# A change to a kernel

A Trainium2 kernel in raw Bass. Each change is traced through the code before it is run; then its result is given, and at the end why.

## The inputs

From the reference program:

~~~python
kernel_name = 'mk_xattn_seq_d4_seqx_r8_43d06f'
~~~

The reference program's inputs, by name, type and shape:

~~~text
x: float32 [32, 64, 256]
ctx_2048: float32 [32, 64, 256]
mask_Bx1xSxS2_ff0: float32 [32, 1, 64, 64]
mask_1x1xSxS2_fc1: float32 [1, 1, 64, 64]
mask_Bx1xSxS2_ff1: float32 [32, 1, 64, 64]
L0_xattn_ln1_scale: float32 [256]
L0_xattn_ln1_offset: float32 [256]
L0_xattn_wq1: float32 [256, 2048]
L0_xattn_bq1: float32 [2048]
L0_xattn_wk1: float32 [256, 2048]
L0_xattn_bk1: float32 [2048]
L0_xattn_wv1: float32 [256, 2048]
L0_xattn_bv1: float32 [2048]
L0_xattn_wo1: float32 [2048, 256]
L0_xattn_bo1: float32 [256]
L0_xattn_bias_k1: float32 [1, 1, 16, 128]
L0_xattn_bias_v1: float32 [1, 1, 16, 128]
L0_xattn_ln2_scale: float32 [256]
L0_xattn_ln2_offset: float32 [256]
L0_xattn_wq2: float32 [256, 2048]
L0_xattn_bq2: float32 [2048]
L0_xattn_wk2: float32 [256, 2048]
L0_xattn_bk2: float32 [2048]
L0_xattn_wv2: float32 [256, 2048]
L0_xattn_bv2: float32 [2048]
L0_xattn_wo2: float32 [2048, 256]
L0_xattn_bo2: float32 [256]
L0_xattn_bias_k2: float32 [1, 1, 16, 128]
L0_xattn_bias_v2: float32 [1, 1, 16, 128]
L0_xattn_ln_mlp_scale: float32 [256]
L0_xattn_ln_mlp_offset: float32 [256]
L0_xattn_w_fc1: float32 [256, 1024]
L0_xattn_b_fc1: float32 [1024]
L0_xattn_w_fc2: float32 [1024, 256]
L0_xattn_b_fc2: float32 [256]
L1_xattn_Wq: float32 [256, 256]
L1_xattn_bq: float32 [256]
L1_xattn_Wk: float32 [256, 64]
L1_xattn_bk: float32 [64]
L1_xattn_Wv: float32 [256, 64]
L1_xattn_bv: float32 [64]
L1_xattn_Wo: float32 [256, 256]
L1_xattn_bo: float32 [256]
L1_xattn_gamma: float32 [256]
L1_xattn_beta: float32 [256]
L2_xattn_Wn: float32 [64, 64]
L2_xattn_bn: float32 [64]
L2_xattn_Wm: float32 [64, 64]
L2_xattn_bm: float32 [64]
L2_xattn_Wl: float32 [64, 64]
L2_xattn_bl: float32 [64]
L2_xattn_Wo: float32 [64, 64]
L2_xattn_bo: float32 [64]
L3_xattn_ln1_s: float32 [256]
L3_xattn_ln1_b: float32 [256]
L3_xattn_w_qkv: float32 [256, 768]
L3_xattn_b_qkv: float32 [768]
L3_xattn_w_ao: float32 [256, 256]
L3_xattn_b_ao: float32 [256]
L3_xattn_ln2_s: float32 [256]
L3_xattn_ln2_b: float32 [256]
L3_xattn_w_q: float32 [256, 256]
L3_xattn_b_q: float32 [256]
L3_xattn_w_kv: float32 [256, 512]
L3_xattn_b_kv: float32 [512]
L3_xattn_w_co: float32 [256, 256]
L3_xattn_b_co: float32 [256]
L3_xattn_ln3_s: float32 [256]
L3_xattn_ln3_b: float32 [256]
L3_xattn_w1: float32 [256, 1024]
L3_xattn_b1: float32 [1024]
L3_xattn_w2: float32 [1024, 256]
L3_xattn_b2: float32 [256]
~~~

## The kernel

This version passes the check below. Parts that the changes do not touch are left out, as marked.

~~~python
from contextlib import ExitStack
import numpy as np
import concourse.bass as bass
from concourse import mybir
F32 = mybir.dt.float32
F32R = mybir.dt.float32r
ALU = mybir.AluOpType
ACT = mybir.ActivationFunctionType
AX = mybir.AxisListType.X
P = 128
BATCH, SEQ, D = 32, 64, 256
TOK = BATCH * SEQ
NT = TOK // P
GT = 4
NG = NT // GT
GN = GT * P
CH = D // P
HB = P // SEQ
CROSSED_CONTEXT = True
class Chip:
# ... lines 21 to 25 left out
        self.one = self.sb("one", [P, 1])
        self.ctx_moments = self.sb("ctx_moments", [P, NT, 2])
        self.x_stats = self.sb("x_stats", [P, NT, 6])
        self.x_moments = self.sb("x_moments", [P, NT, 2])
        self.ctx_inverse = self.sb("ctx_inverse", [P, NT])
        self.minus_half = self.sb("minus_half", [P, 1])
        self.ctx_hi = self.sb("ctx_hi", [P, CH, TOK], F32R)
        self.ctx_lo = self.sb("ctx_lo", [P, CH, TOK], F32R)
        self.h_hi = self.sb("h_hi", [P, CH, TOK], F32R)
        self.h_lo = self.sb("h_lo", [P, CH, TOK], F32R)
    def sb(self, name, shape, dtype=F32, stack=None):
        return (stack or self.stack).enter_context(self.nc.sbuf_tensor(name, shape, dtype))
    def ps(self, name, shape, stack):
        return stack.enter_context(self.nc.psum_tensor(name, shape, F32))
    def sem(self, name):
        self.stage_sems.append(self.nc.alloc_semaphore(name=name))
        return self.stage_sems[-1]
# ... lines 43 to 48 left out
def measure(chip, dve, t):
    return dve.bn_stats(tile_of(chip.x_stats, t), tile_of(chip.x, t))
# ... lines 51 to 67 left out
def columns(vector):
    return vector.rearrange("(c p) -> p c", p=P)
def load(chip):
    nc, I = chip.nc, chip.inputs
    with ExitStack() as stack:
        rows = chip.sb("ctx_rows", [P, NT, D], F32, stack)
        turned = [chip.ps(f"ctx_turned{g}", [P, CH, GN], stack) for g in range(NG)]
        whole = [chip.sb(f"ctx_whole{i}", [P, CH, GN], F32, stack) for i in range(2)]
        whole_done = chip.sem("ctx_whole_done")
# ... lines 77 to 85 left out
            def _(sp):
                for g in range(NG):
                    sp.dma_start(rows[:, g * GT:(g + 1) * GT, :],
                                 ctx_rows[:, g * GT:(g + 1) * GT, :]).then_inc(rows_in[g], 16)
                for g in range(NG):
                    sp.dma_start(chip.x[:, g * GT:(g + 1) * GT, :], x_rows[:, g * GT:(g + 1) * GT, :]).then_inc(x_in[g], 16)
            @block.gpsimd
            def _(pool):
                pool.memset(chip.one[:], 1.0)
                pool.memset(chip.minus_half[:], -0.5)
                pool.memset(chip.ident[:], 0.0).then_inc(ident_set, 1)
                pool.wait_ge(ident_set, 1)
                pool.affine_select(out=chip.ident[:], in_=chip.ident[:], compare_op=ALU.not_equal, fill=1.0,
                                   base=0, pattern=[[-1, P]], channel_multiplier=1).then_inc(ident_set, 1)
                for g in range(NG):
                    for c in range(CH):
                        pool.wait_ge(whole_done, CH * g + c + 1)
                        pool.tensor_tensor(chip.ctx_lo[:, c, g * GN:(g + 1) * GN], whole[g % 2][:, c, :],
                                           chip.ctx_hi[:, c, g * GN:(g + 1) * GN].bitcast(F32), ALU.subtract).then_inc(lo_done, 1)
            @block.tensor
            def _(pe):
                pe.wait_ge(ident_set, 2)
                for g in range(NG):
                    pe.wait_ge(rows_in[g], 16)
                    for c in range(CH):
                        crossed = turned[g][:, c, :].rearrange("p (m b a k) -> p m a b k", b=HB, a=2, k=SEQ)
                        for j in range(GT):
                            last = pe.transpose(crossed[:, j // 2, j % 2, :, :],
                                                rows[:, g * GT + j, c * P:(c + 1) * P], chip.ident[:])
                        last.then_inc(ctx_turned, 1)
            @block.scalar
            def _(act):
                for g in range(NG):
                    for c in range(CH):
                        act.wait_ge(ctx_turned, CH * g + c + 1)
                        act.activation(chip.ctx_hi[:, c, g * GN:(g + 1) * GN], turned[g][:, c, :],
                                       ACT.Copy).then_inc(hi_done, 1)
                        if g >= 2:
                            act.wait_ge(lo_done, (g - 2) * CH + c + 1)
                        act.activation(whole[g % 2][:, c, :], turned[g][:, c, :], ACT.Copy).then_inc(whole_done, 1)
# ... lines 126 to 138 left out
def turn_input(chip, tag, scale=None, offset=None, beside=None, bare=False):
    nc = chip.nc
    scaled_norm = scale is not None
    norm = scaled_norm or bare
    beside = beside or {}
    with ExitStack() as stack:
        def sb(name, shape, dtype=F32):
            return chip.sb(f"{tag}_{name}", shape, dtype, stack)
        def sem(name):
            return chip.sem(f"{tag}_{name}")
        spread, inverse = sb("spread", [P, NT]), sb("inverse", [P, NT])
        rows = sb("rows", [P, NT, D]) if norm else chip.x
        TB = 3
        whole = [sb(f"whole{b}", [P, CH, GN]) for b in range(2)]
        gain = sb("gain", [P, 2, CH])
        turned = [chip.ps(f"{tag}_turned{b}", [P, CH, GN], stack) for b in range(TB)]
        gain_in, gathered, spread_done, inverse_done, rows_done, turned_done, hi_done, whole_done, lo_done = (
            sem(s) for s in ("gain_in", "gathered", "spread_done", "inverse_done", "rows_done", "turned_done",
                             "hi_done", "whole_done", "lo_done"))
        with nc.Block() as block:
            @block.sync
            def _(sp):
                if scaled_norm:
                    sp.dma_start(gain[:, 0, :], columns(scale), allow_slow_non_contiguous=True).then_inc(gain_in, 16)
                    sp.dma_start(gain[:, 1, :], columns(offset), allow_slow_non_contiguous=True).then_inc(gain_in, 16)
                if "sync" in beside:
                    beside["sync"](sp)
                if scaled_norm:
                    sp.wait_ge(gain_in, 32)
            @block.gpsimd
            def _(pool):
                if norm:
                    invert_spread(chip, pool, 1e-5, spread, inverse, gathered, spread_done, inverse_done)
                if "gpsimd" in beside:
                    beside["gpsimd"](pool)
# ... lines 174 to 207 left out
            def _(dve):
# ... lines 209 to 213 left out
                if norm:
                    gather_moments(chip, dve, gathered)
                    for t in range(NT):
                        if t % GT == 0:
                            dve.wait_ge(inverse_done, t // GT + 1)
                        dve.tensor_scalar(rows[:, t, :], chip.x[:, t, :], chip.x_moments[:, t, 0:1], inverse[:, t:t + 1],
                                          ALU.subtract, ALU.mult).then_inc(rows_done, 1)
                for g in range(NG):
# ... lines 222 to 235 stand in the diff
    SCALE = 1.0 / float(np.sqrt(np.float32(K)))
    I = chip.inputs
    wt = {k: I[f"L0_xattn_{k}{n}"] for k in ("wq", "wk", "wv", "wo", "bq", "bk", "bv", "bo", "bias_k", "bias_v")}
# ... lines 239 to 242 left out
    HP = 2
    ITEMS = HP * NG
    PASSES = H // HP
    with ExitStack() as keep:
# ... lines 247 to 267 left out
            def sb(name, shape, dtype=F32):
                return chip.sb(f"{tag}_{name}", shape, dtype, stack)
# ... lines 270 to 294 left out
            def tensor(pe):
                pe.wait_ge(rows_in, 80)
                for i in range(5):
                    last = pe.transpose(cols_ps[:, i, :], bias_rows[:, i, :], chip.ident[0:H, 0:H])
                last.then_inc(cols_turned, 1)
# ... lines 300 to 312 left out
        with ExitStack() as stack:
            def sb(name, shape, dtype=F32):
                return chip.sb(f"{tag}_{name}", shape, dtype, stack)
            def split(name, shape):
                return sb(name + "_hi", shape, F32R), sb(name + "_lo", shape, F32R)
# ... lines 318 to 360 left out
            with nc.Block() as block:
# ... lines 362 to 552 left out
                def _(dve):
# ... lines 554 to 556 left out
                    def slots(i, j, this, mid, prev):
# ... lines 558 to 608 left out
                        if prev and p == HP - 1:
                            rows, _ = tiles(j - 2)
# ... lines 611 to 613 left out
                            dve.tensor_tensor(chip.x[:, rows, :], o_ps[:], chip.x[:, rows, :], ALU.add).then_inc(added, 1)
                            if not mid:
                                dve.wait_ge(added, PASSES * NG)
# ... lines 617 to 623 stand in the diff
    with ExitStack() as stack:
        def sb(name, shape, dtype=F32):
            return chip.sb(f"{tag}_{name}", shape, dtype, stack)
        def sem(name):
            return chip.sem(f"{tag}_{name}")
        if prepared:
            w1_hi, w1_lo, w2_hi, w2_lo, b1_cols, b2_row = prepared
        else:
            raw1, raw2 = sb("raw1", [P, CH, FC * P]), sb("raw2", [P, FC, D])
            w1_hi, w1_lo = sb("w1_hi", [P, CH, FC * P], F32R), sb("w1_lo", [P, CH, FC * P], F32R)
            w2_hi, w2_lo = sb("w2_hi", [P, FC, D], F32R), sb("w2_lo", [P, FC, D], F32R)
            b1_rows, b1_cols, b2_row = sb("b1_rows", [FC, P]), sb("b1_cols", [P, FC]), sb("b2_row", [P, D])
        b1_in, b2_in, w1_in, w2_in, b1_turned, b1_ready, w_hi_done, w_lo_done = (
            sem(s) for s in ("b1_in", "b2_in", "w1_in", "w2_in", "b1_turned", "b1_ready", "w_hi_done", "w_lo_done"))
        def prepare(before):
# ... lines 639 to 648 left out
            def tensor(pe):
                pe.wait_ge(b1_in, 16)
                pe.transpose(b1_ps[:], b1_rows[:], chip.ident[0:FC, 0:FC]).then_inc(b1_turned, 1)
            def vector(dve):
                dve.wait_ge(w_hi_done, 1)
                dve.tensor_tensor(w1_lo[:], raw1[:], w1_hi[:].bitcast(F32), ALU.subtract).then_inc(w_lo_done, 1)
                dve.wait_ge(b1_turned, 1)
                dve.tensor_copy(b1_cols[:], b1_ps[:]).then_inc(b1_ready, 1)
            turn_input(chip, f"{tag}h", scale, offset, dict(sync=sync, gpsimd=gpsimd, tensor=tensor, vector=vector))
        if not prepared:
            with ExitStack() as before:
                prepare(before)
        hidden = [sb(f"hidden{b}", [P, GN]) for b in range(2)]
# ... lines 662 to 667 stand in the diff
            sem(s) for s in ("b2_added", "hidden_made", "hidden_done", "hi_done", "lo_done", "used", "out_free"))
        with nc.Block() as block:
            @block.gpsimd
            def _(pool):
                if not prepared:
# ... lines 673 to 678 stand in the diff
                    tokens = slice(g * GN, (g + 1) * GN) if isinstance(g, int) else bass.ds(g * GN, GN)
                    if not (isinstance(g, int) and g == 0 and f < 2):
                        pe.wait_ge(hidden_done, g * FC + f - 1)
                    for c in range(CH):
                        last = product(pe, hidden_ps[f % 2][:], w1_hi[:, c, f * P:(f + 1) * P],
# ... lines 684 to 690 stand in the diff
                        elif more:
                            first(g + 1, f + LEAD - FC)
                        if f == 0:
                            if not prepared:
                                pe.wait_ge(w_lo_done, 2)
                            pe.wait_ge(out_free, g + 1)
                        pe.wait_ge(hi_done, g * FC + f + 1)
                        pe.wait_ge(lo_done, g * FC + f + 1)
                        for t in range(GT):
# ... lines 700 to 711 stand in the diff
                    again = not (isinstance(g, int) and g == 0 and f < 2)
                    act.wait_ge(hidden_made, g * FC + f + 1)
                    if again:
                        act.wait_ge(lo_done, g * FC + f - 1)
                    act.activation(hidden[f % 2][:], hidden_ps[f % 2][:], function,
                                   bias=b1_cols[:, f:f + 1]).then_inc(hidden_done, 1)
                    act.wait_ge(hidden_done, g * FC + f + 1)
# ... lines 719 to 730 left out
            def _(dve):
                def low(g, f):
                    dve.wait_ge(hi_done, g * FC + f + 1)
                    dve.tensor_tensor(hidden_lo[f % 2][:], hidden[f % 2][:], hidden_hi[f % 2][:].bitcast(F32),
                                      ALU.subtract).then_inc(lo_done, 1)
# ... lines 736 to 742 stand in the diff
                        low(g, f)
                def output(g):
                    dve.wait_ge(used, g * FC + FC)
                    rows = chip.x[:, g * GT:(g + 1) * GT, :] if isinstance(g, int) else chip.x[:, bass.ds(g * GT, GT), :]
                    dve.tensor_tensor(rows, out_ps[:, :, 0:D], rows, ALU.add).then_inc(out_free, 1)
                    dve.wait_ge(out_free, g + 2)
                dve.memset(idle[:], 0.0).then_inc(out_free, 1)
# ... lines 750 to 758 left out
                with dve.Fori(0, NG - 2) as g:
                    output(g)
                    lows(g + 1, g)
# ... lines 762 to 831 stand in the diff
    QB = D // P
    QS = 2 * QB
    PER = HALF // HD
    VC = kv_heads * HD
    KB = max(1, VC // P)
    CHUNK = 16
    CT = heads // CHUNK
    PH = len(phases)
    TILES = PH * NT
    CHUNKS = TILES * CT
    HW = HD + 1
    LAG = 3
# ... lines 844 to 848 left out
    NGS = PH * NG
    GS = GT * CT
# ... lines 851 to 856 left out
    def sem(name):
        return chip.sem(f"{tag}_{name}")
# ... lines 859 to 881 left out
    def normed_pair(s):
        t = added_tile(s - 1) if s > 0 else None
        return t // 2 if t is not None and t % 2 == 1 and (t < TILES - NT or following) else None
# ... lines 885 to 890 left out
    with ExitStack() as keep:
        def sb(name, shape, dtype=F32):
            return chip.sb(f"{tag}_{name}", shape, dtype, keep)
        def split(name, shape):
            return sb(name + "_hi", shape, F32R), sb(name + "_lo", shape, F32R)
# ... lines 896 to 903 stand in the diff
            ph["mask_bias"] = sb(f"mask_bias{i}", [P, ph["mask_tiles"], SEQ]) if multiply else None
        with ExitStack() as stack:
# ... lines 906 to 910 left out
            prepared = [phase_weights(chip, f"{tag}{i}", ph, stack, heads, kv_heads, score_scale, multiply, by_set, ordered)
                        for i, ph in enumerate(phases)]
# ... lines 913 to 918 stand in the diff
                pool.memset(side_mask[:], 1.0).then_inc(masks_made, 1)
                pool.wait_ge(masks_made, 1)
# ... lines 921 to 935 left out
            def tensor(pe):
                for p in prepared:
                    p["tensor"](pe)
# ... lines 939 to 948 left out
        kb = [sb(f"kb{b}", [P, KB, GT * HB, PER, SEQ]) for b in range(2)]
        score = [sb(f"score{b}", [P, CHUNK, SEQ]) for b in range(LAG)]
        top = [sb(f"top{b}", [P, CHUNK]) for b in range(LAG)]
        weight_t = sb("weight_t", [P, CHUNK // 2, P])
        inverse = sb("inverse", [P, heads])
# ... lines 954 to 960 stand in the diff
        out_ps = chip.ps(f"{tag}_out_ps", [P, 2, D], stack)
        banks = (bank_a, bank_b)
        q_made, k_made, q_taken, k_taken, parts_act, parts_dve, value_made, value_taken, bo_added = (
            sem(s) for s in ("q_made", "k_made", "q_taken", "k_taken", "parts_act", "parts_dve", "value_made", "value_taken", "bo_added"))
        scores_made, masked, biased, top_done, shifted, exp_done = (
            sem(s) for s in ("scores_made", "masked", "biased", "top_done", "shifted", "exp_done"))
        turned = [sem(f"turned{i}") for i in range(2)]
# ... lines 968 to 979 stand in the diff
            return len(FIRST_ACT) + g * PARTS
        def made_before(what, s):
            return (QB if what == "q" else KB) + sum(1 for i in range(s) if (j := job_of(i)) and j[0] == what)
# ... lines 983 to 987 left out
        def pair_columns(h, m):
            return h[:, :, m % (NT // 2) * 2 * P:(m % (NT // 2) + 1) * 2 * P]
        with nc.Block() as block:
            @block.sync
            def _(sp):
                if "sync" in extra:
                    extra["sync"](sp)
            @block.gpsimd
            def _(pool):
# ... lines 997 to 1001 left out
                def shift(s):
                    pool.wait_ge(top_done, s + 1)
                    pool.tensor_tensor(score[s % LAG][:], score[s % LAG][:], top[s % LAG][:].rearrange("p (h a) -> p h a", a=1)
                                       .to_broadcast([P, CHUNK, SEQ]), ALU.subtract).then_inc(shifted, 1)
                def bias(s):
                    ph, t = phases[s // CT // NT], s // CT % NT
                    mb = ph["mask_bias"][:, 0:1, :] if ph["mask_tiles"] == 1 else ph["mask_bias"][:, t:t + 1, :]
                    pool.wait_ge(masked, s + 1)
                    pool.tensor_tensor(score[s % LAG][:], score[s % LAG][:], mb.to_broadcast([P, CHUNK, SEQ]),
                                       ALU.add).then_inc(biased, 1)
                def spread_of_pair(m):
# ... lines 1013 to 1021 stand in the diff
                    if tile_start(s) is not None:
                        add_bias(tile_start(s))
                    if s < CHUNKS:
# ... lines 1025 to 1033 left out
            def _(pe):
# ... lines 1035 to 1053 left out
                def scores(s):
                    T = s // CT
# ... lines 1056 to 1089 left out
                def attend(c):
                    T = c // CT
# ... lines 1092 to 1115 left out
                def output(T):
                    wo = phases[T // NT]["w"]["o"]
                    pe.wait_ge(o_lo_done, T + 1)
                    for c in range(CH):
                        last = product(pe, out_ps[:, 1, :], o_t[0][:, c, :], o_t[1][:, c, :], wo[0][:, c, :], wo[1][:, c, :],
                                       start=c == 0, stop=c == CH - 1)
                    last.then_inc(out_made, 1)
# ... lines 1123 to 1137 left out
                for s in range(SLOTS):
# ... lines 1139 to 1155 left out
                    if job is not None:
                        if c >= 0:
                            pe.wait_ge(turned_taken[1], c + 1)
                        else:
                            pe.wait_ge(q_taken, made_before("q", s))
                            pe.wait_ge(k_taken, made_before("k", s))
                        project(bank_b, *job)
                    if 0 <= c < CHUNKS:
# ... lines 1164 to 1171 stand in the diff
                    bias_cols = phases[g // NG]["bias_cols"]
                    act.wait_ge(k_made, g * KB + x + 1)
                    act.activation(kc[:, x, :], src[:], ACT.Identity, bias=bias_cols[:, BK + x:BK + x + 1]).then_inc(k_taken, 1)
                def spread(m, g):
                    act.wait_ge(k_taken, g * KB + m // PER + 1)
                    out, in_, own = part(m, g, kc)
                    act.activation(out, in_, ACT.Copy, scale=own).then_inc(parts_act, 1)
# ... lines 1179 to 1185 left out
                def take_values(m):
                    act.wait_ge(value_made, m + 1)
                    at = 2 * m % VR * HB
                    for a in range(2):
                        src = bank_a[a * SEQ:(a + 1) * SEQ, 0:2 * VC].rearrange("p (n h j f) -> p j n h f", n=2, j=2, f=HD)
                        own = slice(at + a * HB, at + a * HB + 2) if phases[2 * m // NT]["crossed"] else slice(at + a, at + a + HB + 1, HB)
                        for j in range(2):
# ... lines 1193 to 1201 stand in the diff
                for x in range(KB):
                    take_keys(banks[x], x, 0)
                    for m in FIRST_ACT:
                        if m // PER == x:
# ... lines 1206 to 1211 stand in the diff
                    if done is not None:
                        take_rows(done)
                    if normed_pair(s) is not None:
                        take_normed(normed_pair(s))
                    parts, g = spread_of(s)
# ... lines 1217 to 1229 left out
            def _(dve):
# ... lines 1231 to 1265 left out
                def add_output(T):
                    t = T % NT
                    dve.wait_ge(bo_added, T + 1)
                    dve.wait_ge(out_made, T + 1)
                    dve.tensor_tensor(chip.x[:, t, :], out_ps[:, 1, :], chip.x[:, t, :], ALU.add).then_inc(out_added, 1)
                    dve.wait_ge(out_added, T + 1)
                    measure(chip, dve, t).then_inc(ln_measured, 1)
                def gather(m):
                    dve.wait_ge(ln_measured, 2 * m + 2)
# ... lines 1275 to 1292 stand in the diff
                        take_queries(banks[n % 2], x, 0)
                for m in FIRST_DVE:
                    dve.wait_ge(k_taken, m // PER + 1)
                    out, in_, own = part(m, 0, kc)
                    dve.tensor_scalar(out, in_, own, None, ALU.mult).then_inc(parts_dve, 1)
                for s in range(SLOTS):
                    done, job, added = ended_tile(s), job_of(s), added_tile(s)
                    if done is not None:
                        normalise(done)
                    if added is not None:
# ... lines 1303 to 1310 stand in the diff
                        rest_of_rows(done)
                    if not multiply and s < CHUNKS:
                        find_top(s)
# ... lines 1314 to 1321 left out
def phase_weights(chip, tag, ph, stack, heads, kv_heads, score_scale, multiply, by_set, ordered):
    HD = D // heads
    GROUPS = heads // kv_heads
    HALF = 64
    QB = D // P
    VC = kv_heads * HD
    KB = max(1, VC // P)
# ... lines 1329 to 1331 left out
    normed = ph["normed"] if ph["norm"] is not None else ""
    def sem(name):
        return chip.sem(f"{tag}_{name}")
# ... lines 1335 to 1343 left out
    gain = sbp("gain", [P, 2, CH])
# ... lines 1345 to 1347 left out
        sem(s) for s in ("raw_in", "mask_in", "bias_in", "bias_spread", "bias_turned", "bias_ready",
                         "mask_ready", "ordered_done", "w_hi_done", "w_lo_done"))
# ... lines 1350 to 1444 left out
    return dict(sync=sync, tensor=tensor, scalar=scalar, vector=vector)
# ... lines 1446 to 1448 left out
        def sb(name, shape):
            return chip.sb(f"{tag}_{name}", shape, F32, stack)
        spread, inverse, away = sb("spread", [P, NT]), sb("inverse", [P, NT]), sb("away", [P, NT])
        gain, shift = sb("gain", [P, D]), sb("shift", [P, D])
        rows = sb("rows", [P, NT, D])
        gain_in, shift_in, gathered, spread_done, inverse_done, away_done, rows_done, scaled, done = (
            chip.sem(f"{tag}_{s}") for s in ("gain_in", "shift_in", "gathered", "spread_done", "inverse_done", "away_done",
                                             "rows_done", "scaled", "done"))
# ... lines 1457 to 1461 left out
            def _(sp):
                sp.dma_start(gain[:], gamma.rearrange("(a n) -> a n", a=1).to_broadcast([P, D])).then_inc(gain_in, 16)
                sp.dma_start(shift[:], beta.rearrange("(a n) -> a n", a=1).to_broadcast([P, D])).then_inc(shift_in, 16)
                beside["sync"](sp)
            @block.gpsimd
            def _(pool):
                beside["gpsimd"](pool)
                invert_spread(chip, pool, 1e-6, spread, inverse, gathered, spread_done, inverse_done)
                pool.wait_ge(gain_in, 16)
                for g in range(NG):
                    pool.wait_ge(rows_done, g * GT + GT)
                    part = rows[:, g * GT:(g + 1) * GT, :]
                    pool.tensor_tensor(part, part, same_for_all(gain), ALU.mult).then_inc(scaled, 1)
            @block.scalar
            def _(act):
                for g in range(NG):
                    act.wait_ge(away_done, g + 1)
                    for j in range(GT):
                        t = g * GT + j
                        act.activation(rows[:, t, :], chip.x[:, t, :], ACT.Identity, bias=away[:, t:t + 1],
                                       scale=inverse[:, t:t + 1]).then_inc(rows_done, 1)
# ... lines 1483 to 1507 left out
def layer0_mlp(chip):
    I = chip.inputs
# ... lines 1510 to 1512 left out
def layer1(chip):
    I = {k[9:]: v for k, v in chip.inputs.items() if k.startswith("L1_xattn_")}
    phase = dict(q=(I["Wq"], I["bq"]), k=(I["Wk"], I["bk"]), v=(I["Wv"], I["bv"]), o=(I["Wo"], I["bo"]), norm=None,
                 source=(chip.ctx_hi, chip.ctx_lo), crossed=True, mask=chip.inputs["mask_Bx1xSxS2_ff0"])
# ... lines 1517 to 1523 stand in the diff
    (q, k, v), (k2, v2) = parts(I["w_qkv"], I["b_qkv"], 3), parts(I["w_kv"], I["b_kv"], 2)
    phases = [dict(q=q, k=k, v=v, o=(I["w_ao"], I["b_ao"]), norm=(I["ln1_s"], I["ln1_b"]), normed="qkv",
                   source=(chip.h_hi, chip.h_lo), crossed=False, mask=chip.inputs["mask_1x1xSxS2_fc1"]),
              dict(q=(I["w_q"], I["b_q"]), k=k2, v=v2, o=(I["w_co"], I["b_co"]), norm=(I["ln2_s"], I["ln2_b"]), normed="q",
# ... lines 1528 to 1538 stand in the diff
    NB = HB * CH
    tag = "l2"
    with ExitStack() as stack:
        def sb(name, shape):
            return chip.sb(f"{tag}_{name}", shape, F32, stack)
        def sem(name):
            return chip.sem(f"{tag}_{name}")
        context = sb("context", [P, NT, D])
        w_rows, w_cols = sb("w_rows", [P, 4, P]), sb("w_cols", [P, 4, P])
        bias = sb("bias", [P, 4])
# ... lines 1549 to 1565 left out
        normed = [sb(f"normed{b}", [P, 2, D]) for b in range(2)]
# ... lines 1567 to 1577 left out
        mo_ps, out_ps = chip.ps(f"{tag}_mo_ps", [P, 512], stack), chip.ps(f"{tag}_out_ps", [P, 512], stack)
        normed_done, conv_made, value_made, maps_done, value_done, score_made, top_done, exp_done, inv_done, weight_a, weight_b = (
            sem(s) for s in ("normed_done", "conv_made", "value_made", "maps_done", "value_done", "score_made",
                             "top_done", "exp_done", "inv_done", "weight_a", "weight_b"))
        turned_taken = [sem(f"turned_taken{b}") for b in range(HB)]
        turned, mo_made, mo_done, out_made, out_done = (
            sem(s) for s in ("turned", "mo_made", "mo_done", "out_made", "out_done"))
# ... lines 1585 to 1747 left out
def build(nc, inputs, out):
    with ExitStack() as stack:
        chip = Chip(nc, inputs, stack)
        load(chip)
# ... lines 1752 to 1759 stand in the diff
    from concourse.bass_utils import run_bass_kernel_spmd as _run
    nc = _bacc.Bacc("TRN2", target_bir_lowering=False, num_devices=1)
    arrays, aps = {}, {}
# ... lines 1763 to 1770 left out
~~~

## The check

Each version is built for the chip and then run in the instruction-level simulator with its race detector on. The run must end, and the outputs must be finite and agree with the reference within bounds. A version can fail by a data race, a semaphore race, a deadlock, NaN or inf, wrong values, a read of memory that it has not written, or a refusal by the build. The simulator fills memory that was never written with NaN and refuses most reads of bytes that still belong to an earlier tile.

## Change 1, to the kernel above

~~~diff
--- before.py
+++ after.py
@@ -222,14 +222,6 @@
                     if g == NG - 1 and "vector" in beside:
                         beside["vector"](dve)
                     rest(g)
-def store(chip, out):
-    rows = out.rearrange("b s d -> (b s) d").rearrange("(t p) d -> p t d", p=P)
-    stored = chip.sem("stored")
-    with chip.nc.Block() as block:
-        @block.sync
-        def _(sp):
-            sp.dma_start(rows, chip.x[:]).then_inc(stored, 16)
-            sp.wait_ge(stored, 16)
 def wide_attention(chip, tag, n):
     nc = chip.nc
     H, K = 16, 128
@@ -617,7 +609,7 @@
                                 for t in range(NT - GT, NT):
                                     measure(chip, dve, t)
                     passes(dve, slots)
-def dense_mlp(chip, tag, scale, offset, w1, b1, w2, b2, function, prepared=None):
+def dense_mlp(chip, tag, scale, offset, w1, b1, w2, b2, function, prepared=None, out=None):
     nc = chip.nc
     FC = w1.shape[1] // P
     LEAD = 2
@@ -662,6 +654,7 @@
         hidden_hi = [sb(f"hidden_hi{b}", [P, GN], F32R) for b in range(2)]
         hidden_lo = [sb(f"hidden_lo{b}", [P, GN], F32R) for b in range(2)]
         idle = sb("idle", [P, 1])
+        tile_made, tile_added, stored = sem("tile_made"), sem("tile_added"), sem("stored")
         hidden_ps = [chip.ps(f"{tag}_hidden_ps{b}", [P, GN], stack) for b in range(2)]
         out_ps = chip.ps(f"{tag}_out_ps", [P, GT, 512], stack)
         b2_added, hidden_made, hidden_done, hi_done, lo_done, used, out_free = (
@@ -673,6 +666,17 @@
                     pool.wait_ge(b2_in, 16)
                 pool.tensor_tensor(chip.x[:], chip.x[:], b2_row[:].rearrange("p (a n) -> p a n", a=1)
                                    .to_broadcast([P, NT, D]), ALU.add).then_inc(b2_added, 1)
+            @block.sync
+            def _(sp):
+                if out is not None:
+                    for g in range(NG - 1):
+                        own = slice(g * GT, (g + 1) * GT)
+                        sp.wait_ge(out_free, g + 2)
+                        sp.dma_start(out[:, own, :], chip.x[:, own, :]).then_inc(stored, 16)
+                    for j in range(GT):
+                        sp.wait_ge(tile_added, j + 1)
+                        sp.dma_start(out[:, NT - GT + j, :], chip.x[:, NT - GT + j, :]).then_inc(stored, 16)
+                    sp.wait_ge(stored, 16 * (NG - 1 + GT))
             @block.tensor
             def _(pe):
                 def first(g, f):
@@ -684,7 +688,7 @@
                                        w1_lo[:, c, f * P:(f + 1) * P], chip.h_hi[:, c, tokens],
                                        chip.h_lo[:, c, tokens], start=c == 0, stop=c == CH - 1)
                     last.then_inc(hidden_made, 1)
-                def group(g, more):
+                def group(g, more, by_tile=False):
                     for f in range(FC):
                         if f + LEAD < FC:
                             first(g, f + LEAD)
@@ -700,12 +704,14 @@
                             tok = slice(t * P, (t + 1) * P)
                             last = product(pe, out_ps[:, t, 0:D], hidden_hi[f % 2][:, tok], hidden_lo[f % 2][:, tok],
                                            w2_hi[:, f, :], w2_lo[:, f, :], start=f == 0, stop=f == FC - 1)
+                            if by_tile and f == FC - 1 and t < GT - 1:
+                                last.then_inc(tile_made, 1)
                         last.then_inc(used, 1)
                 for f in range(LEAD):
                     first(0, f)
                 with pe.Fori(0, NG - 1) as g:
                     group(g, True)
-                group(NG - 1, False)
+                group(NG - 1, False, out is not None)
             @block.scalar
             def _(act):
                 def chunk(g, f):
@@ -736,7 +742,7 @@
                 def lows(g, done=None):
                     for f in range(LEAD, FC):
                         low(g, f)
-                        if done is not None and f - LEAD < GT:
+                        if done is not None and out is None and f - LEAD < GT:
                             measure(chip, dve, done * GT + f - LEAD)
                 def lead(g):
                     for f in range(LEAD):
@@ -762,70 +768,95 @@
                     lead(g + 2)
                 output(NG - 2)
                 lows(NG - 1, NG - 2)
-                output(NG - 1)
-                for t in range(NT - GT, NT):
-                    measure(chip, dve, t)
-def mlp_weights(chip, tag, w1, b1, w2, b2, norm, keep, LAST):
+                if out is not None:
+                    for j in range(GT):
+                        if j < GT - 1:
+                            dve.wait_ge(tile_made, j + 1)
+                        else:
+                            dve.wait_ge(used, NG * FC)
+                        own = chip.x[:, NT - GT + j, :]
+                        dve.tensor_tensor(own, out_ps[:, j, 0:D], own, ALU.add).then_inc(tile_added, 1)
+                else:
+                    output(NG - 1)
+                    for t in range(NT - GT, NT):
+                        measure(chip, dve, t)
+def mlp_weights(chip, tag, w1, b1, w2, b2, norm, keep):
     FC = w1.shape[1] // P
-    def views(flat):
-        half = CH * FC * P
-        return (flat[:, 0:half].rearrange("p (c n) -> p c n", c=CH), flat[:, half:2 * half].rearrange("p (f n) -> p f n", f=FC))
-    (w1_hi, w2_hi), (w1_lo, w2_lo) = (views(t[:].rearrange("p c n -> p (c n)")) for t in (chip.ctx_hi, chip.ctx_lo))
+    PIECE = 512
+    HALVES = FC * P // PIECE
+    FIRST = 10
+    AFTER = (0, 0, 1, 1)
     def sb(name, shape):
         return chip.sb(f"{tag}_{name}", shape, F32, keep)
-    b1_row, b1_cols, b2_row, gain = sb("b1_row", [1, FC * P]), sb("b1_cols", [P, FC]), sb("b2_row", [P, D]), sb("gain", [P, 2, CH])
+    b1_cols, b2_row, gain = sb("b1_cols", [P, FC]), sb("b2_row", [P, D]), sb("gain", [P, 2, CH])
+    raw1 = sb("raw1", [P, PIECE])
+    found_in = chip.sem(f"{tag}_small_in")
+    def head_sync(sp):
+        for i in range(2):
+            sp.dma_start(gain[:, i, :], columns(norm[i]), allow_slow_non_contiguous=True).then_inc(found_in, 16)
+        sp.dma_start(b1_cols[:], b1.rearrange("(f p) -> p f", p=P), allow_slow_non_contiguous=True).then_inc(found_in, 16)
+        sp.dma_start(b2_row[:], b2.rearrange("(a n) -> a n", a=1).to_broadcast([P, D])).then_inc(found_in, 16)
+        sp.wait_ge(found_in, 64)
+    def parts(found):
+        w1_hi, w1_lo = (found["place"][:, i, :].rearrange("p (c n) -> p c n", c=CH) for i in range(2))
+        w2_hi, w2_lo = (t[:].rearrange("p c n -> p (c n)")[:, 0:FC * D].rearrange("p (f n) -> p f n", f=FC)
+                        for t in (chip.ctx_hi, chip.ctx_lo))
+        return w1_hi, w1_lo, w2_hi, w2_lo
     def beside(found):
-        small_in, w1_in, w2_in, w1_hi_done, w2_hi_done, w2_lo_done, b1_made, b1_ready = (
-            chip.sem(f"{tag}_{x}") for x in ("small_in", "w1_in", "w2_in", "w1_hi_done", "w2_hi_done", "w2_lo_done", "b1_made", "b1_ready"))
-        bank = found["bank"]
-        raw1, raw2 = views(found["spare"])
+        w1_in, w2_in, w1_hi_done, w1_lo_done, w2_hi_done, w2_lo_done = (
+            chip.sem(f"{tag}_{x}") for x in ("w1_in", "w2_in", "w1_hi_done", "w1_lo_done", "w2_hi_done", "w2_lo_done"))
+        w1_hi, w1_lo, w2_hi, w2_lo = parts(found)
+        raw2 = found["spare"].rearrange("p (f n) -> p f n", n=D)[:, 0:FC, :]
+        pieces = [(c, slice(h * PIECE, (h + 1) * PIECE)) for c in range(CH) for h in range(HALVES)]
+        quarter = FC // len(AFTER)
+        def piece_of(k):
+            i = (k + FIRST) // 2
+            return i if (k + FIRST) % 2 == 0 and 0 <= i < len(pieces) else None
         def sync(sp):
-            for i in range(2):
-                sp.dma_start(gain[:, i, :], columns(norm[i]), allow_slow_non_contiguous=True).then_inc(small_in, 16)
-            sp.dma_start(b1_row[:], b1.rearrange("(a n) -> a n", a=1)).then_inc(small_in, 16)
-            sp.dma_start(b2_row[:], b2.rearrange("(a n) -> a n", a=1).to_broadcast([P, D])).then_inc(small_in, 16)
-            for free, count in found["free"]:
+            for i, (c, cols) in enumerate(pieces):
+                if i > 0:
+                    sp.wait_ge(w1_lo_done, i)
+                sp.dma_start(raw1[:], w1[c * P:(c + 1) * P, cols]).then_inc(w1_in, 16)
+            for free, count in found["spare_free"]:
                 sp.wait_ge(free, count)
-            sp.dma_start(raw1, w1.rearrange("(c p) n -> p c n", p=P)).then_inc(w1_in, 16)
             sp.dma_start(raw2, w2.rearrange("(f p) n -> p f n", p=P)).then_inc(w2_in, 16)
-            sp.wait_ge(small_in, 64)
         def scalar(act, k):
-            if k == 0:
-                act.wait_ge(w1_in, 16)
-                act.wait_ge(small_in, 64)
-                for c in range(CH):
-                    last = act.activation(w1_hi[:, c, :], raw1[:, c, :], ACT.Copy, scale=gain[:, 0, c:c + 1])
-                last.then_inc(w1_hi_done, 1)
-            if k == 1:
-                act.wait_ge(w2_in, 16)
-                act.activation(w2_hi, raw2, ACT.Copy).then_inc(w2_hi_done, 1)
+            i = piece_of(k)
+            if i is not None:
+                c, cols = pieces[i]
+                if i == 0:
+                    for free, count in found["place_free"]:
+                        act.wait_ge(free, count)
+                act.wait_ge(w1_in, 16 * (i + 1))
+                act.activation(w1_hi[:, c, cols], raw1[:], ACT.Copy).then_inc(w1_hi_done, 1)
+            for n, after in enumerate(AFTER):
+                if k == after:
+                    if n == 0:
+                        act.wait_ge(w2_in, 16)
+                        for free, count in found["context_free"]:
+                            act.wait_ge(free, count)
+                    own = slice(n * quarter, (n + 1) * quarter)
+                    act.activation(w2_hi[:, own, :], raw2[:, own, :], ACT.Copy).then_inc(w2_hi_done, 1)
         def gpsimd(pool, k):
-            if k == 2:
-                pool.wait_ge(w2_hi_done, 1)
-                pool.tensor_tensor(w2_lo, raw2, w2_hi.bitcast(F32), ALU.subtract).then_inc(w2_lo_done, 1)
-        def tensor(pe, k):
-            if k == LAST:
-                pe.wait_ge(*found["bank_free"])
-                pe.wait_ge(w1_in, 16)
-                pe.wait_ge(small_in, 64)
-                for f in range(FC):
-                    own = slice(f * P, (f + 1) * P)
-                    pe.matmul(bank[:, f:f + 1], b1_row[0:1, own], chip.one[0:1, 0:1], start=True, stop=False)
-                    for c in range(CH):
-                        last = pe.matmul(bank[:, f:f + 1], raw1[:, c, own], gain[:, 1, c:c + 1], start=False, stop=c == CH - 1)
-                last.then_inc(b1_made, 1)
+            for n, after in enumerate(AFTER):
+                if k == after + 1:
+                    own = slice(n * quarter, (n + 1) * quarter)
+                    pool.wait_ge(w2_hi_done, n + 1)
+                    pool.tensor_tensor(w2_lo[:, own, :], raw2[:, own, :], w2_hi[:, own, :].bitcast(F32),
+                                       ALU.subtract).then_inc(w2_lo_done, 1)
         def vector(dve, k):
-            if k == LAST:
-                dve.wait_ge(b1_made, 1)
-                dve.tensor_copy(b1_cols[:], bank[:, 0:FC]).then_inc(b1_ready, 1)
-                dve.wait_ge(w1_hi_done, 1)
-                for c in range(CH):
-                    dve.scalar_tensor_tensor(w1_lo[:, c, :], raw1[:, c, :], gain[:, 0, c:c + 1], w1_hi[:, c, :].bitcast(F32),
-                                             ALU.mult, ALU.subtract)
-        return dict(sync=sync, scalar=scalar, gpsimd=gpsimd, tensor=tensor, vector=vector)
-    return beside, (w1_hi, w1_lo, w2_hi, w2_lo, b1_cols, b2_row)
-def narrow_attention(chip, tag, heads, kv_heads, phases, score_scale, multiply, before, beside=None, following=False):
+            i = piece_of(k)
+            if i is not None:
+                c, cols = pieces[i]
+                dve.wait_ge(w1_hi_done, i + 1)
+                dve.tensor_tensor(w1_lo[:, c, cols], raw1[:], w1_hi[:, c, cols].bitcast(F32), ALU.subtract).then_inc(w1_lo_done, 1)
+        return dict(sync=sync, scalar=scalar, gpsimd=gpsimd, vector=vector)
+    def finished(found):
+        return (*parts(found), b1_cols, b2_row)
+    return dict(head_sync=head_sync, beside=beside, finished=finished, gain=gain)
+def narrow_attention(chip, tag, heads, kv_heads, phases, score_scale, multiply, before, beside=None, place=None):
     nc = chip.nc
+    following = beside is not None
     HD = D // heads
     GROUPS = heads // kv_heads
     HALF = 64
@@ -896,8 +927,12 @@
         head_mask = sb("head_mask", [P, PER])
         vb = sb("vb", [P, VR * HB, kv_heads, HW])
         for i, ph in enumerate(phases):
-            ph["w"] = {"q": split(f"wq{i}", [P, CH, D]), "k": split(f"wk{i}", [P, CH, KB * P]),
-                       "v": split(f"wv{i}", [P, CH, VC]), "o": split(f"wo{i}", [P, CH, D])}
+            if i == 0 and place is not None:
+                four = place[:].rearrange("p i (k c n) -> p i k c n", k=4, c=CH)
+                ph["w"] = {k: (four[:, 0, x, :, :], four[:, 1, x, :, :]) for x, k in enumerate("qkvo")}
+            else:
+                ph["w"] = {"q": split(f"wq{i}", [P, CH, D]), "k": split(f"wk{i}", [P, CH, KB * P]),
+                           "v": split(f"wv{i}", [P, CH, VC]), "o": split(f"wo{i}", [P, CH, D])}
             ph["bias_cols"], ph["bo_row"] = sb(f"bias_cols{i}", [P, NV]), sb(f"bo_row{i}", [P, D])
             ph["mask_tiles"] = 1 if multiply and ph["mask"].shape[0] == 1 else NT
             ph["masks"] = sb(f"masks{i}", [P, ph["mask_tiles"], SEQ])
@@ -913,6 +948,8 @@
             def sync(sp):
                 for p in prepared:
                     p["sync"](sp)
+                if beside:
+                    beside["head_sync"](sp)
             def gpsimd(pool):
                 pool.memset(head_pick[:], 1.0)
                 pool.memset(vb[:], 0.0)
@@ -954,7 +991,7 @@
         rows = sb("rows", [P, D])
         o_t = split("o_t", [P, CH, P])
         normed = sb("normed", [P, 2, D])
-        ln_spread, ln_inverse = sb("ln_spread", [P, NT]), sb("ln_inverse", [P, NT])
+        ln_spread, ln_inverse, ln_away = sb("ln_spread", [P, NT]), sb("ln_inverse", [P, NT]), sb("ln_away", [P, NT])
         score_ps = [chip.ps(f"{tag}_score_ps{b}", [P, CHUNK, SEQ], stack) for b in range(2)]
         bank_a, bank_b = chip.ps(f"{tag}_turn_value_ps", [P, 512], stack), chip.ps(f"{tag}_turn_proj_ps", [P, 512], stack)
         attn_ps = chip.ps(f"{tag}_attn_ps", [P, 512], stack)
@@ -968,12 +1005,14 @@
         turned_taken = [sem(f"turned_taken{i}") for i in range(2)]
         attn_made, inverse_done, rows_done, rows_turned, o_hi_done, o_lo_done, out_made, out_added = (
             sem(s) for s in ("attn_made", "inverse_done", "rows_done", "rows_turned", "o_hi_done", "o_lo_done", "out_made", "out_added"))
-        ln_measured, ln_gathered, ln_spread_done, ln_inverse_done, normed_done, normed_turned, h_hi_done, h_lo_done = (
-            sem(s) for s in ("ln_measured", "ln_gathered", "ln_spread_done", "ln_inverse_done", "normed_done", "normed_turned",
+        whole_done = sem("whole_done")
+        ln_measured, ln_gathered, ln_spread_done, ln_inverse_done, ln_away_done, normed_done, normed_turned, h_hi_done, h_lo_done = (
+            sem(s) for s in ("ln_measured", "ln_gathered", "ln_spread_done", "ln_inverse_done", "ln_away_done", "normed_done", "normed_turned",
                              "h_hi_done", "h_lo_done"))
-        extra = beside(dict(bank=bank_b, bank_free=(turned_taken[1], CHUNKS), spare=kb[NGS % 2][:].rearrange("p k u h f -> p (k u h f)"),
-                            free=((value_made, TILES // 2), (k_made, NGS * KB), (q_made, NGS * QB), (scores_made, CHUNKS - GS)))) \
-            if beside else {}
+        found = dict(place=place, place_free=((out_made, NT),), spare=kb[NGS % 2][:].rearrange("p k u h f -> p (k u h f)"),
+                     spare_free=((scores_made, CHUNKS - GS),), context_free=((value_made, TILES // 2), (k_made, NGS * KB)))
+        extra = beside["beside"](found) if beside else {}
+        whole = sb("whole", [P, CH, 2 * P]) if beside else None
         FIRST_ACT = [m for m in range(PARTS) if m % 2 == 0]
         FIRST_DVE = [m for m in range(PARTS) if m % 2 == 1]
         def parts_by_act(g):
@@ -1013,9 +1052,13 @@
                     two = slice(m % (NT // 2) * 2, m % (NT // 2) * 2 + 2)
                     pool.wait_ge(ln_gathered, m + 1)
                     pool.tensor_scalar(ln_spread[:, two], chip.x_moments[:, two, 1], 1e-5, None, ALU.add).then_inc(ln_spread_done, 1)
-                    pool.wait_ge(ln_spread_done, m + 1)
+                    pool.wait_ge(ln_spread_done, 2 * m + 1)
                     pool.tensor_tensor(ln_inverse[:, two], ln_spread[:, two], chip.minus_half[:].to_broadcast([P, 2]),
                                        ALU.pow).then_inc(ln_inverse_done, 1)
+                    pool.wait_ge(ln_inverse_done, m + 1)
+                    pool.tensor_tensor(ln_spread[:, two], chip.x_moments[:, two, 0], ln_inverse[:, two], ALU.mult).then_inc(ln_spread_done, 1)
+                    pool.wait_ge(ln_spread_done, 2 * m + 2)
+                    pool.tensor_scalar(ln_away[:, two], ln_spread[:, two], -1.0, None, ALU.mult).then_inc(ln_away_done, 1)
                 for s in range(SLOTS):
                     if multiply and 0 <= s - 1 < CHUNKS:
                         shift(s - 1)
@@ -1164,8 +1207,6 @@
                         attend(c)
                     if done is not None:
                         output(done)
-                    if "tensor" in extra:
-                        extra["tensor"](pe, s - CHUNKS)
             @block.scalar
             def _(act):
                 def take_keys(src, x, g):
@@ -1193,9 +1234,26 @@
                             to = vb[j * SEQ:(j + 1) * SEQ, own, :, 0:HD].rearrange("p n (h j) f -> p j n h f", j=2)
                             last = act.activation(to[:, j, :, :, :], src[:, j, :, :, :], ACT.Copy)
                     last.then_inc(value_taken, 1)
+                def norm(m):
+                    act.wait_ge(ln_away_done, m + 1)
+                    if m > 0:
+                        act.wait_ge(normed_turned, m)
+                    for a in range(2):
+                        t = (2 * m + a) % NT
+                        last = act.activation(normed[:, a, :], chip.x[:, t, :], ACT.Identity, bias=ln_away[:, t:t + 1],
+                                              scale=ln_inverse[:, t:t + 1])
+                    last.then_inc(normed_done, 1)
                 def take_normed(m):
                     act.wait_ge(normed_turned, m + 1)
-                    act.activation(pair_columns(chip.h_hi, m), bank_a[:].rearrange("p (c n) -> p c n", c=CH), ACT.Copy).then_inc(h_hi_done, 1)
+                    hi, turned_ = pair_columns(chip.h_hi, m), bank_a[:].rearrange("p (c n) -> p c n", c=CH)
+                    if 2 * m < TILES - NT:
+                        act.activation(hi, turned_, ACT.Copy).then_inc(h_hi_done, 1)
+                    else:
+                        gain = beside["gain"]
+                        for x in range(CH):
+                            last = act.activation(hi[:, x, :], turned_[:, x, :], ACT.Identity, bias=gain[:, 1, x:x + 1],
+                                                  scale=gain[:, 0, x:x + 1])
+                        last.then_inc(h_hi_done, 1)
                 def exponent(c):
                     act.wait_ge(shifted, c + 1)
                     act.activation(score[c % LAG][:], score[c % LAG][:], ACT.Exp).then_inc(exp_done, 1)
@@ -1206,6 +1264,8 @@
                             spread(m, 0)
                 for s in range(SLOTS):
                     c, done, job = s - LAG, ended_tile(s), job_of(s)
+                    if normed_pair(s) is not None:
+                        norm(normed_pair(s))
                     if 0 <= c < CHUNKS:
                         take_weights(c, 0)
                         take_weights(c, 1)
@@ -1275,18 +1335,19 @@
                     for T in (2 * m, 2 * m + 1):
                         last = dve.bn_aggr(chip.x_moments[:, T % NT, :], chip.x_stats[:, T % NT, :])
                     last.then_inc(ln_gathered, 1)
-                def norm(m):
-                    dve.wait_ge(ln_inverse_done, m + 1)
-                    if m > 0:
-                        dve.wait_ge(normed_turned, m)
-                    for a in range(2):
-                        t = (2 * m + a) % NT
-                        last = dve.tensor_scalar(normed[:, a, :], chip.x[:, t, :], chip.x_moments[:, t, 0:1], ln_inverse[:, t:t + 1],
-                                                 ALU.subtract, ALU.mult)
-                    last.then_inc(normed_done, 1)
                 def rest_of_normed(m):
+                    turned_ = bank_a[:].rearrange("p (c n) -> p c n", c=CH)
+                    if 2 * m >= TILES - NT:
+                        gain = beside["gain"]
+                        dve.wait_ge(normed_turned, m + 1)
+                        for x in range(CH):
+                            last = dve.tensor_scalar(whole[:, x, :], turned_[:, x, :], gain[:, 0, x:x + 1], gain[:, 1, x:x + 1],
+                                                     ALU.mult, ALU.add)
+                        last.then_inc(whole_done, 1)
+                        dve.wait_ge(whole_done, m + 1 - (TILES - NT) // 2)
+                        turned_ = whole[:]
                     dve.wait_ge(h_hi_done, m + 1)
-                    dve.tensor_tensor(pair_columns(chip.h_lo, m), bank_a[:].rearrange("p (c n) -> p c n", c=CH),
+                    dve.tensor_tensor(pair_columns(chip.h_lo, m), turned_,
                                       pair_columns(chip.h_hi, m).bitcast(F32), ALU.subtract).then_inc(h_lo_done, 1)
                 for n, (what, x) in enumerate([("k", x) for x in range(KB)] + [("q", x) for x in range(QB)]):
                     if what == "q":
@@ -1303,8 +1364,6 @@
                         add_output(added)
                     if multiply and 0 <= s - 1 < CHUNKS:
                         find_top(s - 1)
-                    if normed_pair(s) is not None:
-                        norm(normed_pair(s))
                     if s < CHUNKS:
                         mask_scores(s)
                     if done is not None:
@@ -1517,7 +1576,7 @@
     narrow_attention(chip, "l1a", 32, 8, [phase], 1.0 / float(np.sqrt(np.float32(8))), False,
                      lambda hooks: turn_input(chip, "l1ah", beside=hooks))
     chip.end_stage()
-def layer3(chip):
+def layer3(chip, out):
     I = {k[9:]: v for k, v in chip.inputs.items() if k.startswith("L3_xattn_")}
     def parts(w, b, n):
         return [(w[:, i * D:(i + 1) * D], b[i * D:(i + 1) * D]) for i in range(n)]
@@ -1528,11 +1587,12 @@
                    source=(chip.ctx_hi, chip.ctx_lo), crossed=True, mask=chip.inputs["mask_Bx1xSxS2_ff1"])]
     mlp = (I["w1"], I["b1"], I["w2"], I["b2"])
     with ExitStack() as keep:
-        beside, prepared = mlp_weights(chip, "l3w", *mlp, (I["ln3_s"], I["ln3_b"]), keep, 3)
+        place = chip.sb("l3w_place", [P, 2, 4 * CH * D], F32R, keep)
+        beside = mlp_weights(chip, "l3w", *mlp, (I["ln3_s"], I["ln3_b"]), keep)
         narrow_attention(chip, "l3a", 16, 16, phases, 1.0 / float(np.sqrt(np.float32(16))), True,
-                         lambda hooks: turn_input(chip, "l3ah", beside=hooks, bare=True), beside, following=True)
+                         lambda hooks: turn_input(chip, "l3ah", beside=hooks, bare=True), beside, place)
         chip.end_stage()
-        dense_mlp(chip, "l3m", None, None, *mlp, ACT.Gelu_apprx_tanh, prepared)
+        dense_mlp(chip, "l3m", None, None, *mlp, ACT.Gelu_apprx_tanh, beside["finished"](dict(place=place)), out)
 def layer2(chip):
     nc = chip.nc
     I = {k[9:]: v for k, v in chip.inputs.items() if k.startswith("L2_xattn_")}
@@ -1752,8 +1812,7 @@
         layer0(chip)
         layer1(chip)
         layer2(chip)
-        layer3(chip)
-        store(chip, out)
+        layer3(chip, out.rearrange("b s d -> (b s) d").rearrange("(t p) d -> p t d", p=P))
 _OUT = (BATCH, SEQ, D)
 def kernel(**inputs):
     import concourse.bacc as _bacc
~~~

### Trace

1. The hunks, in order.
- `store` removed; `dense_mlp` gains `out`.
- New semaphores `tile_made`, `tile_added`, `stored`; a sync block stores `chip.x` by group and by tile.
- `group(..., by_tile)` increments `tile_made`; `lows` skips `measure` when `out` is given; the VectorE tail adds `out_ps[:, j]` tile by tile.
- `mlp_weights` rewritten: `raw1` [P, 512], `head_sync`, `w1` staged in pieces into `place`, `w2` into `ctx_hi`/`ctx_lo`; tensor hook and `b1_row` removed.
- `narrow_attention`: phase 0 weights live in `place`; `ln_away`, `whole`, `whole_done`, `ln_away_done` added.
- GpSimd `spread_of_pair` gains two instructions.
- `norm` moves from VectorE to ScalarE; `take_normed` and `rest_of_normed` apply `gain`.
- `layer3` allocates `place`; `build` passes `out`.

2. Numbers for layer 3: NT = 16, PH = 2, TILES = 32, heads = 16, CT = 1, CHUNKS = 32. `following` is true there, false in layer 1, as before. `place` holds 4·2·256 = 2048 per half; `parts` splits that by CH = 2 into 1024 = FC·P, so FC = 8. Then HALVES = 2, four pieces, quarter = 2. `w2_hi` takes 8·256 = 2048 of 4096 context columns. `kb` has KB·8·PER·64 = 2·8·4·64 = 4096 columns, enough for `raw2`. All shapes agree.

3. `rest_of_normed` against `take_normed`. Both read `bank_a`, a [P, 512] fp32 tile, exactly one bank, on all 128 partitions.
- Before the change VectorE ran `dve.wait_ge(h_hi_done, m + 1)` first, so its read of `bank_a` followed ScalarE's.
- For 2m < 16 (m = 0..7) that order stands: `turned_` is read only after the `h_hi_done` wait.
- For 2m ≥ 16 (m = 8..15) VectorE runs `dve.wait_ge(normed_turned, m + 1)` and then two `tensor_scalar(whole[:, x, :], turned_[:, x, :], ...)`.
- ScalarE runs `act.wait_ge(normed_turned, m + 1)` and then two activations reading `turned_[:, x, :]`.
- Do these pairs occur? `normed_pair` returns t // 2 for odd t when `following`, so t = 17 gives m = 8 and t = 31 gives m = 15.

4. Does anything order the two reads at m = 8? Both engines are released by `normed_turned` reaching 9. The `h_hi_done` wait now stands after the `whole` writes, and `whole_done` is waited on only by VectorE itself. `take_normed` holds no wait on any VectorE semaphore. In the ScalarE slot, `take_weights` and `take_rows(done)` precede `take_normed`; VectorE instructions that wait on those do not thereby wait on `take_normed`. The call site of `rest_of_normed` is left out, but the function itself moved the guarding wait below the read. The Trainium skill, PSUM — Partial Sum Buffer, states that any two engines on one bank and quadrant collide, a ScalarE read against a VectorE read included, and must be kept apart by semaphore. Eight pairs, m = 8..15, carry an unordered bank access.

5. Reuse of `whole`. At m = 9 the write follows the subtraction of m = 8, which read `whole`, on VectorE. The wait `normed_turned ≥ 10` comes through TensorE, whose waits before overwriting `bank_a` are left out. The count is right: m = 8 waits for 9 − 8 = 1, m = 15 for 8.

6. `spread_of_pair`. `ln_spread_done` takes two increments per pair: m = 0 waits 1 then 2, m = 15 waits 31 then 32. The rewrite of `ln_spread` follows `ln_inverse_done ≥ m + 1`, which closes the `pow` read. `ln_away` = −mean·inverse, and ScalarE forms x·inverse + away after `ln_away_done ≥ m + 1`, which matches the removed formula. That wait also covers `ln_inverse`.

7. Moved `norm`. Can ScalarE hang at the top of slot s? `normed_pair(s)` uses `added_tile(s - 1)`, so the addition belongs to VectorE's previous slot, which needs only ScalarE work of earlier slots. The position of `gather` and `spread_of_pair` in their slots is left out. The write to `normed` keeps `normed_turned ≥ m`. ScalarE's read of `chip.x` precedes later writes by `add_bias`, whose waits are left out.

8. `w1` pieces. `piece_of(k)` gives pieces 0..3 at k = −10, −8, −6, −4, that is slots 22..28 if the hooks pass `s - CHUNKS`. Sync waits `w1_lo_done ≥ i` before refilling `raw1`; that subtraction waited `w1_hi_done`, so both readers are finished, and one DMA is in flight on `w1_in` at a time. Piece 0 waits `out_made ≥ 16`, the last phase 0 output projection, issued after every phase 0 use of q, k and v weights; matmuls complete in program order, as the Trainium skill, TensorE: Matmul & The Clock Gate, states. `w1_lo` writes inherit that through `w1_hi_done`.

9. `w2` quarters. ScalarE at k = 0 waits `w2_in`, `value_made ≥ 16`, `k_made ≥ 16`, the last readers of the context. GpSimd handles n = 0, 1 at k = 1 and n = 2, 3 at k = 2, each after `w2_hi_done ≥ n + 1`. The old `LAST` of 3 shows that k reaches 2. Dropping `q_made` is harmless, since queries in phase 1 come from `h`.

10. `head_sync`. Four DMAs, one wait for the full 64, inside the earlier block, so `gain`, `b1_cols` and `b2_row` are written before use. `gain` is now applied per partition to the transposed `h`, replacing the fold into `w1` and `b1`; the arithmetic is equivalent.

11. The `dense_mlp` tail. At f = FC − 1, tiles 0..2 increment `tile_made`, tile 3 increments `used` to 32; no matmul carries two increments. `out_ps` is [P, 4, 512], one bank per tile, so VectorE's read of bank j does not meet TensorE's write of bank j + 1. `out_free` starts at 1 from the memset, and `output(g)` raises it to g + 2, which sync awaits for g = 0..2. `stored` is awaited only at 16·7 = 112, its full total. The order against `b2_added` rests on a left-out VectorE wait ahead of the first output.

12. Space. `place` adds 16 KiB but replaces 16 KiB of phase 0 splits; `raw1` and `whole` add 2 KiB each, `b1_row` frees 4 KiB. In `dense_mlp`, `place` stays live where the attention buffers are gone. The total cannot be formed from the printed lines.

13. Weighing. Steps 6 and 8 to 11 close on their semaphores; steps 5 and 7 rest partly on left-out lines. Step 4 leaves a definite fault: from pair m = 8 of layer 3, ScalarE and VectorE read `bank_a` with only a common wait on `normed_turned` and no order between them. The forecast is a PSUM bank conflict, reported as a data race at `rest_of_normed(8)`.

Verdict before the run: it fails with a data race (chance of passing: 25 in 100).

### Result

The version failed with a data race.

~~~text
PsumBankConflict: PSUM bank conflict (core 0): DVE READ(l3a_turn_value_ps) and the earlier Activation READ(l3a_turn_value_ps) both use PSUM bank 4, partitions 0-31, and nothing orders them: the earlier instruction is Activation instruction #1681 and engine DVE is only synchronized with Activation instructions through #1679.
Prior Instruction I-11840 : ACT Activation out=[dt.float32r@h_hi_set+2048:[[4096, 128], [1, 256]]] in=[dt.float32@l3a_turn_value_ps_set+256:[[512, 128], [1, 256]], dt.float32@l3w_gain_set+3:[[4, 128], [1, 1]], dt.float32@l3w_gain_set+1:[[4, 128], [1, 1]], 0] func=ActivationFunctionType.Identity  update:S[l3a_h_hi_done]++1
Current Instruction I-12428 : DVE TensorScalarPtr wait:S[l3a_normed_turned]>=9 out=[dt.float32@l3a_whole_set:[[512, 128], [1, 256]]] in=[dt.float32@l3a_turn_value_ps_set:[[512, 128], [1, 256]], dt.float32@l3w_gain_set:[[4, 128], [1, 1]], dt.float32@l3w_gain_set+2:[[4, 128], [1, 1]]] op0=AluOpType.mult reverse0=False op1=AluOpType.add reverse1=False apply_transpose=False is_tensor_scalar_addr=False is_scalar_tensor_tensor=False is_tensor_tensor_scan=False negate_second_output=False 
~~~

## Trying a fix

Step 4 found it. DVE I-12428, released by `l3a_normed_turned` >= 9, is `rest_of_normed(8)`; I-11840, Activation #1681, is the second read in `take_normed(8)`. DVE knows Activation only through #1679. DVE must await `h_hi_done` before reading `bank_a`.

~~~diff
--- before.py
+++ after.py
@@ -1340,5 +1340,5 @@
                     if 2 * m >= TILES - NT:
                         gain = beside["gain"]
-                        dve.wait_ge(normed_turned, m + 1)
+                        dve.wait_ge(h_hi_done, m + 1)
                         for x in range(CH):
                             last = dve.tensor_scalar(whole[:, x, :], turned_[:, x, :], gain[:, 0, x:x + 1], gain[:, 1, x:x + 1],
~~~

The second activation of `take_normed(m)` raises `h_hi_done` to m + 1, so both ScalarE reads precede the `whole` reads, and that wait inherits `normed_turned`. No count or space changes. ScalarE awaits nothing from `rest_of_normed(m)` inside `take_normed(m)`, and VectorE awaited `h_hi_done` in this function already, so a new deadlock is unlikely. The remaining risk is a fault hidden behind this one, in the reuse of `whole`, the moved `norm` or the weight staging, whose neighbours are partly left out. Chance of passing: 80 in 100.

The patched version passed the check.

The run confirms that the `h_hi_done` wait closes the fault in the simulator; the patched version was not run on a chip. It cures the fault: VectorE's two reads into `whole` now follow both ScalarE reads for m = 8 to 15. It gives up only the overlap of those reads, which was the fault. The later `h_hi_done` wait now repeats the first for these pairs and is still needed for m < 8.

## Why change 1 failed

The Trainium skill, PSUM — Partial Sum Buffer, gives the rule: two engines must not access one bank and quadrant at the same time, read against read and disjoint columns included. On a chip an overlap raises `PSUM_COLLISION`, and the reads mostly return wrong data (not run).

Before the change, `dve.wait_ge(h_hi_done, m + 1)` stood ahead of VectorE's only read of `bank_a` in this function.

The trace in hindsight. Steps 3 and 4 decided it. Step 4 concluded without the left-out call site of `rest_of_normed`; the message confirms that the left-out lines give no order at m = 8.

Steps 5, 7 and 11 rested on left-out waits. Step 8 assumed that the hooks pass `s - CHUNKS`, and step 9 inferred the range of k from the old `LAST`. The patched version leaves those lines and the allocations of step 12 unchanged, so these doubts close in the simulator only.

To carry over. When a change adds or moves an access to a PSUM bank, or the wait ahead of it, check that semaphores order it, before or after, against every access by another engine to the same bank and quadrant. A shared wait on the matmul producer does not order two readers of one bank.
